# A change to a kernel

A Trainium2 kernel in raw Bass. Each change is traced through the code before it is run; then its result is given, and at the end why.

## The kernel

This version passes the check below. Parts that the changes do not touch are left out, as marked.

~~~python
import concourse.bass as bass
from concourse import mybir
from contextlib import ExitStack
def adaln_moe_program(nc, x, wqkvT, bias, woT, routerT, gate_up, down, cond, wmod,
                      rope, consts, token_ids, out):
    FP32, BF16, FP16 = mybir.dt.float32, mybir.dt.bfloat16, mybir.dt.float16
    I32, U32 = mybir.dt.int32, mybir.dt.uint32
    ACT, ALU, AX = mybir.ActivationFunctionType, mybir.AluOpType, mybir.AxisListType
    B, S, H = x.shape
    P = 128
    TPB = S // P
    HC = H // P
    NH = 16
    D = H // NH
    E, _, GU = gate_up.shape
    I = GU // 2
# ... lines 17 to 23 left out
    EW = HC * (GU + 1) + H
    EARLY = 32
    GRP = 8
    SCALE = 1.0 / float(D) ** 0.5
    EPS = 1e-5
    FAR = -3.0e38
# ... lines 30 to 36 stand in the diff
            return ctx.enter_context(nc.sbuf_tensor(name, shape, dt))
        def sem(name):
            return ctx.enter_context(nc.semaphore(name))
        arena = sb("arena", [P, E * EW])
        x_sb = sb("x_sb", [P, B * TPB, H])
        gbB = sb("gbB", [P, B, H])
        rows = sb("rows", [P, TPB, ROW])
        cst = sb("cst", [P, 4 * P + NH + E])
        ident = cst[:, 0:P]
        tok = sb("tok", [P, B * TPB + 1], I32)
        router_sb = sb("router_sb", [P, HC, E])
        zero_row = sb("zero_row", [P, ROW])
        expert_w = arena[:, :].rearrange("p (e w) -> p e w", w=EW)
        NXE = 8
        stage = sb("stage", [P, NXE * (ROW + 5) + 2 * HC * CAP + 6 * I + 2 * CAP + NACC * H])
        def region(whole, at, limit):
            cur = [at]
            def take(shape, dt=FP32, parts=P):
                n = 1
                for d in shape:
                    n *= d
                w = n * (2 if dt in (BF16, FP16) else 4) // 4
                v = whole[0:parts, cur[0]:cur[0] + w]
                cur[0] += w
                assert cur[0] <= limit
                v = v if dt == FP32 else v.bitcast(dt)
                names = "abcde"[:len(shape)]
                if len(shape) == 1:
                    return v
                return v.rearrange("p (" + " ".join(names) + ") -> p " + " ".join(names), **dict(zip(names, shape)))
            return take
        ffn = region(stage, 0, stage.shape[1])
        xe = ffn([NXE, ROW])
        xeT = ffn([2, HC * CAP])
# ... lines 71 to 73 left out
        hidT = ffn([2, CAP], parts=I)
# ... lines 75 to 78 left out
        scratch = region(arena, EARLY * EW, E * EW)
        probT = scratch([2, 4 * SC])
        v_aug = scratch([TPB, NH, 32])
        qT = scratch([NH // 2, S], FP16)
        h1T = scratch([HC, S])
        xn = scratch([TPB, H])
        rope1 = scratch([TPB, 2 * H])
        rope2 = scratch([2 * H])
        q_split = scratch([TPB, NH, 4, D], FP16)
        k_split = scratch([TPB, NH, 4, D], FP16)
        att_sb = scratch([2, 512])
        att_tok = scratch([TPB, H])
        attT = scratch([HC, S])
        wqkv_sb = scratch([HC, 3 * H])
# ... lines 93 to 99 stand in the diff
        before = region(arena, at, at + NH * S // 4)
        bias_p = before([3, P], BF16, parts=4 * H // P)
        at += NH * S // 4 + HC * S + TPB * H + (TPB + 1) * 2 * H + TPB * NH * 4 * D
        before = region(arena, at, at + 8 * H)
# ... lines 104 to 110 stand in the diff
        sent = early([TPB, ROW])
        sent_idx = early([TPB, K], U32)
        ident16 = early([P], FP16)
        identb = early([P], BF16)
# ... lines 115 to 117 left out
        onesb = sb("onesb", [P, P], BF16)[:, :]
        pickb = early([NH, P], BF16)
        ones3 = early([P], BF16, parts=3)
        bias3 = early([4 * H], BF16, parts=3)
        condT = sb("condT", [P, 4, HC, B])
# ... lines 123 to 128 stand in the diff
        rmax = sb("rmax", [P, TPB, NH])
        negr = early([TPB, NH])
        neg2 = early([TPB, P // NH, NH], BF16)
        negT = early([S], BF16)
        rden = sb("rden", [P, TPB, NH])
        logit = early([TPB, E])
        logit_rep = early([TPB, E])
        top8 = sb("top8", [P, TPB, K])
        exp8 = sb("exp8", [P, TPB, K])
        sum8 = sb("sum8", [P, TPB])
        sel = early([TPB, E], BF16)
        seen = early([TPB + 1, E], BF16)
        code = early([2, TPB, E])
        code8 = sb("code8", [P, TPB, K])
        slot_idx = sb("slot_idx", [P, TPB, K], U32)
        bank = [ctx.enter_context(nc.psum_tensor(f"bank{i}", [P, 512], FP32)) for i in range(8)]
# ... lines 145 to 150 stand in the diff
        s_w2 = sem("wo_and_router_loaded")
        s_w = sem("attn_weights_loaded")
        s_bias = sem("bias_loaded")
        s_b3 = sem("bias3_moved")
        s_md = sem("mod_stored")
        s_mb = sem("mod_broadcast")
# ... lines 157 to 160 left out
        vch = sem("vector_chain")
# ... lines 162 to 164 left out
        g_zv = sem("v_zeroed")
        s_ct = sem("cond_loaded")
        s_m0 = sem("wmod_front_loaded")
        a_tanh = sem("tanh_cond")
# ... lines 169 to 175 stand in the diff
        v_var1 = sem("variance1_ready")
        a_rs1 = sem("rstd1_guess")
# ... lines 178 to 184 stand in the diff
        a_vaug = sem("v_ready")
        p_qkT = sem("qkT_in_banks")
        v_qT = sem("qT_ready")
        a_kT = sem("kT_ready")
        p_s1 = sem("scores_for_max")
# ... lines 190 to 198 left out
        v_att = sem("att_normalised")
# ... lines 200 to 236 left out
        part = arena[:, 0:NACC * B * TPB * H].rearrange("p (a b t h) -> p a b t h", a=NACC, b=B, t=TPB)
# ... lines 238 to 243 left out
        def back_bank(what, alt):
            return bank[{"attT": (6, 3), "o": (7, 1), "h2T": (0, 2), "router": (7, 1)}[what][alt]]
        def tiles(ts):
            return slice(ts[0], ts[-1] + 1)
        def rope_part(t, n):
            return (rope1[:, t, n * H:(n + 1) * H].rearrange("p (h o d) -> p h o d", h=NH, o=1)
                    .broadcast_to([P, NH, 2, D]))
# ... lines 251 to 253 left out
            def link(ins):
                n[0] += 1
                ins.then_inc(chain, 1)
                eng.wait_ge(chain, n[0])
            def clear():
                eng.sem_clear(chain)
                n[0] = 0
            return link, clear
        @block.sync
# ... lines 263 to 281 stand in the diff
            def load_experts(e0, n, s):
                some = bass.ds(e0, n)
                for k in range(HC):
                    sp.dma_start(expert_w[:, some, k * (GU + 1):k * (GU + 1) + GU],
                                 gate_up[some, k * P:(k + 1) * P, :].rearrange("e p f -> p e f")).then_inc(s, 16)
                sp.dma_start(expert_w[0:I, some, HC * (GU + 1):EW],
                             down[some, :, :].rearrange("e i h -> i e h")).then_inc(s, 16)
            sp.wait_ge(s_zero, 1)
            def fill_slots(n):
                sp.dma_start(slot_rows[n * 1024:(n + 1) * 1024, :].rearrange("(e c) r -> c e r", c=CAP),
# ... lines 292 to 302 stand in the diff
                sp.dma_start(sums[a].rearrange("(n p) h -> p n h", p=P),
                             zero_row[:, None, 0:H].broadcast_to([P, ACCROWS // P, H])).then_inc(s_fill, 16)
            for e0 in range(0, EARLY, GRP):
                load_experts(e0, GRP, s_ew)
            sp.wait_ge(v_slot, B * TPB)
            load_experts(EARLY, GRP, s_lw[0])
            sp.wait_ge(g_scat, 16 * K * B * TPB)
            def load_slots(i, j, first):
                e = GRP * i + j
                if not first:
                    sp.wait_ge(v_meta, e - GRP + 1)
                    sp.wait_ge(p_xeT, e - GRP + 1)
                sp.dma_start(xe[:, j, :], slot_rows.rearrange("(e c) r -> c e r", c=CAP)[:, e, :]).then_inc(xe_ld[j], 16)
            for j in range(GRP):
                load_slots(0, j, True)
            def load_eight(i, s, first_expert, every):
                for j in range(GRP):
                    load_slots(i, j, False)
                    if s is not None and j % every == 0:
                        load_experts(first_expert + 2 * j // every, 2, s)
            load_eight(1, s_lw[1], EARLY + GRP, 2)
            with sp.Fori(2, 6) as i:
                load_eight(i, s_lw[2], EARLY + GRP + 4 * i, 4)
            with sp.Fori(6, E // GRP) as i:
                load_eight(i, None, None, None)
            for a in range(NACC):
                sp.wait_ge(added[a], 16 * adds_before(E, a))
                for b in range(B):
                    sp.dma_start(part[:, a, b, :, :],
                                 sums[a][b * S:(b + 1) * S, :].rearrange("(t p) h -> p t h", p=P)
                                 ).then_inc(sum_ld[a][b], 16)
            for b in range(B):
                sp.wait_ge(v_out, b + 1)
                sp.dma_start(out[b].rearrange("(t p) h -> p t h", p=P), x_sb[:, bass.ts(b, TPB), :]).then_inc(s_out, 16)
            sp.wait_ge(s_out, 16 * B)
        @block.gpsimd
        def _(pool):
            link, clear = linker(pool, gch)
            nc.gpsimd.memset(ones3, 1.0)
            pool.wait_ge(s_bias, 16)
            link(nc.gpsimd.tensor_copy(bias_p[:, 0, :], bias_f[:, 0, :]))
            link(nc.gpsimd.tensor_tensor(bias_f[:, 1, :], bias_f[:, 0, :], bias_p[:, 0, :], ALU.subtract))
            link(nc.gpsimd.tensor_copy(bias_p[:, 1, :], bias_f[:, 1, :]))
# ... lines 346 to 359 stand in the diff
            nc.gpsimd.memset(v_aug[:, :, :, D:D + 1], 1.0)
            nc.gpsimd.tensor_copy(identb, ident)
            nc.gpsimd.tensor_copy(maskb, cst[:, P:2 * P]).then_inc(g_csts, 1)
            nc.gpsimd.tensor_copy(maskTb, cst[:, 2 * P:3 * P])
            nc.gpsimd.tensor_copy(prefixb, cst[:, 3 * P:4 * P])
            nc.gpsimd.tensor_copy(pickb[:, :, :], cst[:, 4 * P:4 * P + NH, None].broadcast_to([P, NH, P])).then_inc(g_csts, 1)
            pool.wait_ge(s_w2, 32)
            def router_columns(e0, e1):
                for k in range(HC):
# ... lines 369 to 373 left out
            def beside_last_attention(n):
# ... lines 375 to 377 left out
                elif n in (5, 6):
                    pool.wait_ge(p_pv, 4 * c + n - 2)
                elif n == 7:
                    pool.wait_ge(p_attq, TPB * B)
                elif n == 8:
                    pool.wait_ge(p_attT, B)
                elif n == 9:
                    pool.wait_ge(p_o, B)
                elif n == 10:
                    pool.wait_ge(p_attT, B + 1)
                elif n == 11:
                    pool.wait_ge(v_x2, B)
            def beside(b, n):
# ... lines 391 to 394 left out
                elif n == 2:
                    pool.wait_ge(p_s2, 12 * c + 10)
                elif n == 3:
                    pool.wait_ge(p_s2, 12 * c + 12)
                elif n == 4:
                    pool.wait_ge(p_pv, 4 * c + 4)
                elif n == 5:
                    pool.wait_ge(p_attq, TPB * c + TPB)
                elif n == 6:
                    pool.wait_ge(p_s1, 12 * it + 2)
                elif n == 7:
                    pool.wait_ge(p_o, it)
                elif n == 8:
                    pool.wait_ge(p_s1, 12 * it + 5)
                elif n == 9:
                    pool.wait_ge(v_x2, it)
                elif n == 10:
                    pool.wait_ge(v_max, 12 * it + 4)
                elif n == 11:
                    pool.wait_ge(p_s1, 12 * it + 6)
                elif n == 12:
                    pool.wait_ge(v_max, 12 * it + 6)
                elif n == 13:
                    pool.wait_ge(p_log, it)
                elif n == 14:
# ... lines 420 to 422 left out
            def scatter(b):
# ... lines 424 to 432 left out
                for t in range(TPB):
                    pool.wait_ge(v_slot, TPB * b + t + 1)
                    for k in range(K):
                        if b < B - 2:
                            beside(b, K * t + k)
                        elif b == B - 2:
# ... lines 439 to 448 left out
            def add_expert(e):
# ... lines 450 to 453 left out
                pool.indirect_dma_start(
                    sums[a], bass.IndirectOffsetOnAxis(ap=meta[:, j, 2:3].bitcast(U32), axis=0),
                    ye[:, j % NACC, :], None, bounds_check=ACCROWS - 1, oob_is_err=True,
                    compute_op=ALU.add).then_inc(added[a], 16)
# ... lines 458 to 460 left out
        def _(act):
            link, clear = linker(act, ach)
            act.wait_ge(s_ct, 16)
            nc.scalar.activation(condT[:, 1, :, :], condT[:, 0, :, :], ACT.Tanh, scale=0.5).then_inc(a_tanh, 1)
            nc.scalar.preload_act_table_set("natural_log_exp_and_others")
            def rstd_guess(rs):
                link(nc.scalar.activation(rs[:, 1, :], rs[:, 0, :], ACT.Ln))
                return nc.scalar.activation(rs[:, 2, :], rs[:, 1, :], ACT.Exp, scale=-0.5)
            act.wait_ge(v_var1, 1)
            rstd_guess(rs1[:, :, 0:TPB]).then_inc(a_rs1, 1)
            act.wait_ge(v_modT, 1)
            def front(it):
                act.wait_ge(p_xnT, it + 1)
                for k in range(HC):
                    nc.scalar.activation(h1T[:, k, :], bank[3][:, k * S:(k + 1) * S], ACT.Identity,
                                         bias=modT[:, k, bass.ts(it, 1)], scale=modT[:, 2 + k, bass.ts(it, 1)]).then_inc(a_h1T, 1)
            def high(it, t):
                act.wait_ge(v_rope, TPB * it + t + 1)
                nc.scalar.activation(q_split[:, t, :, 0:2, :], rope_part(t, 0), ACT.Copy).then_inc(a_hi, 1)
                nc.scalar.activation(k_split[:, t, :, 0::2, :], rope_part(t, 1), ACT.Copy).then_inc(a_hi, 1)
            def softmax(b, it):
                n = 0
                for g in range(4):
                    if g >= 2:
                        act.wait_ge(p_pv, 4 * b + g - 1)
                    for part in range(3):
                        act.wait_ge(p_s2, 12 * b + n + 1)
                        dst = probT[:, g % 2, part * 512:(part + 1) * 512]
                        nc.scalar.activation(dst, bank[4 + n % 3][:, :], ACT.Exp, scale=SCALE).then_inc(a_exp, 1)
                        n += 1
                    if it is not None and g in (1, 2):
                        high(it, g - 1)
                    if g >= 2:
                        half = g - 2
# ... lines 495 to 501 stand in the diff
                act.wait_ge(p_qkT, 4 * it + 2 * t + 2)
                src = bank16[(0, 3)[t]].rearrange("p (g q) -> p g q", q=P)
                for half in range(2):
                    r = slice(64 * half, 64 * half + 64)
                    nc.scalar.activation(kz[r, half::2, t * P:(t + 1) * P], src[r, :, :], ACT.Copy).then_inc(a_kT, 1)
            def att_copy(ts, n, alt):
                act.wait_ge(p_attT, n)
                q = slice(ts[0] * P, (ts[-1] + 1) * P)
                nc.scalar.activation(attT[:, :, q], back_bank("attT", alt)[:, :].rearrange("p (k q) -> p k q", k=HC)[:, :, q],
                                     ACT.Copy).then_inc(a_attT, 1)
# ... lines 512 to 514 left out
            def h2_copy(ts, n, alt):
                act.wait_ge(p_h2T, n)
                q = slice(ts[0] * P, (ts[-1] + 1) * P)
                nc.scalar.activation(h2T[:, :, q], back_bank("h2T", alt)[:, :].rearrange("p (k q) -> p k q", k=HC)[:, :, q],
                                     ACT.Copy).then_inc(a_h2T, 1)
            def exp_sums(ts, n):
                act.wait_ge(v_top, n)
                for t in ts:
                    nc.scalar.activation(exp8[:, t, :], top8[:, t, :], ACT.Exp, bias=rows[:, t, H:H + 1],
                                         accum_out=sum8[:, t:t + 1]).then_inc(a_sum, 1)
# ... lines 525 to 543 stand in the diff
            def one_round(it, more):
                softmax(it - 1, it)
                v_copy(it)
                k_copy(it, 0)
# ... lines 548 to 570 left out
            def expert_steps(i, j, first, last):
                s = GRP * i + j
                if not last:
# ... lines 574 to 576 left out
                    nc.scalar.activation(xeT[:, j % 2, :], bank[j % 2][:, 0:HC * CAP], ACT.Copy).then_inc(a_xeT, 1)
                if not (first and j < 1) and not (last and j > 0):
# ... lines 579 to 583 left out
                    nc.scalar.activation(tanhg[:, q % 2, :], bank[2 + q % 2][:, 0:I], ACT.Tanh, scale=0.5).then_inc(a_tg, 1)
                    if not first:
                        act.wait_ge(v_ye, s - GRP + (j == 0))
                    nc.scalar.activation(gatew[:, q:q + 1], bank[2 + q % 2][:, GU:GU + 1], ACT.Exp,
                                         bias=meta[:, q, 0:1]).then_inc(a_w, 1)
                if not (first and j < 2) and not (last and j > 1):
# ... lines 590 to 593 left out
                    nc.scalar.activation(hidT[:, q % 2, :], bank[4 + q % 2][0:I, 0:CAP], ACT.Copy).then_inc(a_hidT, 1)
# ... lines 595 to 601 left out
        @block.tensor
        def _(pe):
            mm = nc.tensor.matmul
            def keep_warm(n, idle=bank[0]):
# ... lines 606 to 612 stand in the diff
                for k in range(HC):
# ... lines 614 to 628 stand in the diff
                pe.wait_ge(v_xn, it + 1)
                for t in range(TPB):
                    for k in range(HC):
                        last = nc.tensor.transpose(bank[3][:, k * S + t * P:k * S + (t + 1) * P],
                                                   xn[:, t, k * P:(k + 1) * P], ident)
                last.then_inc(p_xnT, 1)
            def qkv(it, t, what=(0, 1)):
                pe.wait_ge(a_h1T, HC * (it + 1))
                for n in what:
# ... lines 638 to 646 stand in the diff
                    pe.wait_ge(a_vaug, it + 1)
                for src, bk in ((q_split, (1, 2)[t]), (k_split, (0, 3)[t])):
                    flat = src[:, t, :, :, :].rearrange("p h a c -> p (h a c)")
                    for g in range(NH // 2):
                        last = nc.tensor.transpose(bank16[bk][:, g * P:(g + 1) * P], flat[:, g * P:(g + 1) * P], ident16)
                    last.then_inc(p_qkT, 1)
            def scores_for_max(it, n0, n1, b):
                for n in range(n0, n1):
                    g, i0, nh, qt = chunks[n]
                    if n in (0, 4):
                        pe.wait_ge(v_qT, TPB * it + qt + 1)
                        pe.wait_ge(a_kT, 2 * (TPB * it + qt + 1))
                    heads = groups[g][i0:i0 + nh]
# ... lines 660 to 667 stand in the diff
                       start=True, stop=False, skip_group_check=True)
                    for i, h in enumerate(heads):
                        last = mm(view[:, i, :], qT[:, h // 2, qt * P:(qt + 1) * P], kz[:, h, 0:w],
                                  start=False, stop=i == len(heads) - 1, skip_group_check=True)
                    last.then_inc(p_s1, 1)
# ... lines 673 to 678 left out
            def attend(b):
                pe.wait_ge(a_negT, b + 1)
                n = 0
                def pv(g):
# ... lines 683 to 687 left out
                    for kt in range(TPB):
                        for i, h in enumerate(groups[g]):
# ... lines 690 to 692 left out
                            last = mm(bank[7][32 * i:32 * i + 32, c + kt * P:c + S], v_aug[:, kt, h, :], src,
                                      start=kt == 0, stop=kt == TPB - 1, skip_group_check=True)
                    last.then_inc(p_pv, 1)
                for g in range(4):
                    for heads, kt in ((groups[g][0:2], 0), (groups[g][2:4], 0), (groups[g], 1)):
                        bk = bank[4 + n % 3]
# ... lines 699 to 702 left out
                        mm(view[:, :, 0:P], identb, maskTb[:, None, :].broadcast_to([P, len(heads), P]),
                           start=True, stop=False, skip_group_check=True)
                        for i, h in enumerate(heads):
                            mm(view[:, i, :], kz[:, h, kt * P:(kt + 1) * P], qT[:, h // 2, kt * P:S],
                               start=False, stop=False, skip_group_check=True)
                            last = mm(view[:, i, :], pickb[:, h, :], negT[:, kt * P:S],
# ... lines 709 to 714 left out
            def att_transposes(b):
                pe.wait_ge(a_att, 2 * b + 2)
                for t in range(TPB):
                    for g in range(4):
                        last = nc.tensor.transpose(bank[4 + t][:, g * P:(g + 1) * P],
                                                   att_sb[:, g // 2, (g % 2) * S + t * P:(g % 2) * S + (t + 1) * P], ident)
                    last.then_inc(p_attq, 1)
            def out_transposes(b, ts, alt):
                for t in ts:
                    pe.wait_ge(v_att, TPB * b + t + 1)
                    for k in range(HC):
                        last = nc.tensor.transpose(back_bank("attT", alt)[:, k * S + t * P:k * S + (t + 1) * P],
                                                   att_tok[:, t, k * P:(k + 1) * P], ident)
                last.then_inc(p_attT, 1)
            def o_proj(ts, n, alt):
                pe.wait_ge(a_attT, n)
                for t in ts:
                    dst = back_bank("o", alt)[:, t * H:(t + 1) * H]
                    for k in range(HC):
                        mm(dst, attT[:, k, t * P:(t + 1) * P], wo_sb[:, k, :], start=k == 0, stop=False)
                    last = mm(dst, ones3, bias3[:, 3 * H:4 * H], start=False, stop=True)
                last.then_inc(p_o, 1)
            def h2_transposes(ts, n, alt):
                pe.wait_ge(v_h2, n)
                for t in ts:
                    for k in range(HC):
                        last = nc.tensor.transpose(back_bank("h2T", alt)[:, k * S + t * P:k * S + (t + 1) * P],
                                                   rows[:, t, k * P:(k + 1) * P], ident)
                last.then_inc(p_h2T, 1)
            def router(ts, n, alt):
                pe.wait_ge(a_h2T, n)
                for t in ts:
                    for k in range(HC):
                        last = mm(back_bank("router", alt)[:, t * E:(t + 1) * E], h2T[:, k, t * P:(t + 1) * P],
                                  router_sb[:, k, :], start=k == 0, stop=k == HC - 1)
                last.then_inc(p_log, 1)
            def ranks(ts, n, alt):
                pe.wait_ge(v_sel, n)
                for t in ts:
                    dst = back_bank("router", alt)[:, 256 + t * E:256 + (t + 1) * E]
                    mm(dst, prefixb, sel[:, t, :], start=True, stop=False)
                    last = mm(dst, onesb, seen[:, t, :], start=False, stop=True)
                last.then_inc(p_cum, 1)
            def one_round(it, more):
# ... lines 759 to 764 left out
                scores_for_max(it, 0, 2, b)
                o_proj(ALL, it, 0)
                scores_for_max(it, 2, 5, b)
                if more:
                    front(it + 1)
                    keep_warm(4)
                    qkv(it + 1, 0)
                else:
                    keep_warm(12)
                scores_for_max(it, 5, 7, b)
                keep_warm(2)
                h2_transposes(ALL, it, 0)
                scores_for_max(it, 7, 8, b)
                router(ALL, it, 0)
                scores_for_max(it, 8, 11, b)
                if more:
                    qkv(it + 1, 1, (0,))
                else:
                    keep_warm(6)
                ranks(ALL, it, 0)
                scores_for_max(it, 11, 12, b)
                if more:
                    qkv(it + 1, 1, (1,))
                keep_warm(4 if more else 8)
# ... lines 789 to 813 stand in the diff
            attend(B - 1)
            att_transposes(B - 1)
            for t in ALL:
                out_transposes(B - 1, (t,), t)
                o_proj((t,), B + t, t)
            for t in ALL:
                keep_warm(4)
# ... lines 821 to 825 left out
            keep_warm(7)
            pe.wait_ge(g_rcol, HC)
            pe.wait_ge(s_ew, 16 * 3 * EARLY // GRP)
            def expert_steps(i, j, first, last_):
                s = GRP * i + j
                if not last_:
# ... lines 832 to 834 left out
                    for k in range(HC):
                        last = nc.tensor.transpose(bank[j % 2][:, k * CAP:(k + 1) * CAP], xe[:, j, k * P:(k + 1) * P], ident)
                    last.then_inc(p_xeT, 1)
                if not (first and j < 1) and not (last_ and j > 0):
# ... lines 839 to 843 left out
                    for k in range(HC):
                        last = mm(bank[2 + q % 2][:, 0:GU + 1], xeT[:, q % 2, k * CAP:(k + 1) * CAP],
                                  expert_w[:, s - 1, k * (GU + 1):(k + 1) * (GU + 1)], start=k == 0, stop=k == HC - 1)
                    last.then_inc(p_gu, 1)
                if not (first and j < 2) and not (last_ and j > 1):
# ... lines 849 to 852 left out
                    nc.tensor.transpose(bank[4 + q % 2][0:I, 0:CAP], hid[:, q % 2, :], ident).then_inc(p_hidT, 1)
                if not (first and j < 3):
# ... lines 855 to 858 left out
                    mm(bank[6 + q % 2][:, 0:H], hidT[:, q % 2, :], expert_w[0:I, s - 3, HC * (GU + 1):EW],
# ... lines 860 to 865 left out
            pe.wait_ge(g_rcol, 2 * HC)
# ... lines 867 to 879 left out
        def _(dve):
# ... lines 881 to 884 left out
            link(V.scalar_tensor_tensor(condT[:, 2, :, :], condT[:, 1, :, :], 1.0, condT[:, 0, :, :], ALU.add, ALU.mult))
            V.tensor_scalar(condT[:, 3, :, :], condT[:, 2, :, :], 0.5, None, ALU.mult).then_inc(v_silu, 1)
            def statistics(n0, n1):
                for n in range(n0, n1):
                    link(V.bn_stats(stats[:, n, :], x_sb[:, n, :]))
                for n in range(n0, n1):
                    link(V.bn_aggr(mv1[:, n, :], stats[:, n, :]))
                V.tensor_scalar(rs1[:, 0, n0:n1], mv1[:, n0:n1, 1], EPS, None, ALU.add).then_inc(v_var1, 1)
            def refine(rs):
                link(V.scalar_tensor_tensor(rs[:, 1, :], rs[:, 2, :], -0.5, rs[:, 2, :], ALU.mult, ALU.mult))
                link(V.tensor_tensor(rs[:, 1, :], rs[:, 1, :], rs[:, 0, :], ALU.mult))
# ... lines 896 to 915 stand in the diff
                    ins = V.tensor_scalar(xn[:, t, :], x_sb[:, n, :], mv1[:, n, 0:1], rs1[:, 3, bass.ts(n, 1)],
                                          ALU.subtract, ALU.mult)
                    if t == TPB - 1:
                        ins.then_inc(v_xn, 1)
                    else:
                        link(ins)
            def rope_tile(it, t):
                dve.wait_ge(p_qkv, TPB * it + t + 1)
                qk = bank[1 + t][:, :]
# ... lines 925 to 927 left out
                cos = rope_sb[:, t, 0, None, :].broadcast_to([P, heads, D])
                sin = rope_sb[:, t, 1, :].rearrange("p (i two) -> p i two", two=2)
                link(V.tensor_tensor(rope1[:, t, :].rearrange("p (m d) -> p m d", d=D),
                                     qk.rearrange("p (m d) -> p m d", d=D), cos, ALU.mult))
                for o in range(2):
                    link(V.tensor_tensor(r2[:, :, :, o], pairs[:, :, :, 1 - o],
                                         sin[:, None, :, o].broadcast_to([P, heads, D // 2]), ALU.mult))
                V.tensor_tensor(rope1[:, t, :], rope1[:, t, :], rope2, ALU.add).then_inc(v_rope, 1)
# ... lines 936 to 941 left out
            def q_copy(it, t):
                dve.wait_ge(p_qkT, 4 * it + 2 * t + 1)
                src = bank16[(1, 2)[t]].rearrange("p (g q) -> p g q", q=P)
                V.tensor_copy(qT[:, :, t * P:(t + 1) * P], src).then_inc(v_qT, 1)
            def maxima(it, n0, n1):
                for n in range(n0, n1):
                    g, i0, nh, qt = chunks[n]
                    par, half = g // 2, g % 2
                    dve.wait_ge(p_s1, 12 * it + n + 1)
                    w = (qt + 1) * P
                    src = bank[4 + n % 3][:, 0:nh * w].rearrange("p (h k) -> p h k", k=w)
                    h0 = par + 8 * half + 2 * i0
                    V.tensor_reduce(rmax[:, qt, h0:h0 + 2 * nh - 1:2], src, AX.X, ALU.max).then_inc(v_max, 1)
            def split_maxima(it):
                dve.wait_ge(v_max, 12 * (it + 1))
                link(V.tensor_scalar(negr[:, :, :], rmax[:, :, :], -1.0, None, ALU.mult))
                link(V.tensor_copy(neg2[:, :, 0, :], negr[:, :, :]))
                V.tensor_tensor(neg2[:, :, 1, :], negr[:, :, :], neg2[:, :, 0, :], ALU.subtract).then_inc(v_neg, 1)
            def attention_out(b):
                for t in range(TPB):
                    dve.wait_ge(p_attq, TPB * b + t + 1)
                    src = bank[4 + t][:, :].rearrange("p (m c) -> p m c", c=32)
                    link(V.reciprocal(rden[:, t, :], src[:, :, D]))
                    dst = att_tok[:, t, :].rearrange("p (m par d) -> p par m d", par=2, d=D)
                    V.tensor_tensor(dst, src[:, :, 0:D].rearrange("p (par m) d -> p par m d", par=2),
                                    rden[:, t, :].rearrange("p (par m o) -> p par m o", par=2, o=1).broadcast_to([P, 2, NH // 2, D]),
                                    ALU.mult).then_inc(v_att, 1)
            def residual(b, ts, n, alt):
                dve.wait_ge(p_o, n)
                dve.wait_ge(s_mb, 32)
                for_all = tiles(ts)
                xb = x_sb[:, bass.ds(TPB * b + ts[0], len(ts)), :]
                link(V.tensor_tensor(r2[:, for_all, :], back_bank("o", alt)[:, :].rearrange("p (t h) -> p t h", t=TPB)[:, for_all, :],
                                     mrow(b, 0, ts), ALU.mult))
                link(V.tensor_tensor(xb, xb, r2[:, for_all, :], ALU.add))
                for t in ts:
                    link(V.bn_stats(stats[:, t, :], x_sb[:, TPB * b + t, :]))
                for t in ts:
                    link(V.bn_aggr(mv2[:, t, :], stats[:, t, :]))
                V.tensor_scalar(rs2[:, 0, for_all], mv2[:, for_all, 1], EPS, None, ALU.add).then_inc(v_x2, 1)
            def hidden_rows(b, ts, n):
# ... lines 983 to 985 left out
                refine(rs2[:, :, a])
                for t in ts:
                    link(V.tensor_scalar(r2[:, t, :], x_sb[:, TPB * b + t, :], mv2[:, t, 0:1], rs2[:, 3, t:t + 1],
                                         ALU.subtract, ALU.mult))
                link(V.tensor_tensor(r2[:, a, :], r2[:, a, :], mrow(b, 2, ts), ALU.mult))
                V.tensor_tensor(rows[:, a, 0:H], r2[:, a, :], mrow(b, 1, ts), ALU.add).then_inc(v_h2, 1)
            def picks(ts, n, alt):
# ... lines 993 to 997 left out
                V.tensor_scalar(rows[:, a, H:H + 1], top8[:, a, 0:1], -1.0, None, ALU.mult).then_inc(v_top, 1)
# ... lines 999 to 1001 left out
                for t in ts:
                    if t + 1 < TPB:
                        link(last)
                        last = V.tensor_tensor(seen[:, t + 1, :], seen[:, t, :], sel[:, t, :], ALU.add)
                last.then_inc(v_sel, 1)
                dve.wait_ge(v_sel, n)
            def slots(b, ts, n, alt):
# ... lines 1009 to 1011 left out
                link(V.scalar_tensor_tensor(code[:, 0, a, :], rank, float(CAP), sel[:, a, :], ALU.is_le, ALU.mult))
                base = cst[:, None, 4 * P + NH:4 * P + NH + E].broadcast_to([P, len(ts), E])
                V.scalar_tensor_tensor(code[:, 1, a, :], rank, -1.0, base, ALU.mult, ALU.add).then_inc(v_rank, 1)
                dve.wait_ge(v_rank, n + 1)
                link(V.tensor_tensor(code[:, 0, a, :], code[:, 0, a, :], code[:, 1, a, :], ALU.mult))
                if len(ts) == TPB:
                    link(V.tensor_tensor(seen[:, 0, :], seen[:, TPB - 1, :], sel[:, TPB - 1, :], ALU.add))
# ... lines 1019 to 1022 left out
                for t in ts:
                    V.tensor_scalar(slot_idx[:, t, :], code8[:, t, :], -1.0, float(BIGSLOT), ALU.mult, ALU.add).then_inc(v_slot, 1)
# ... lines 1025 to 1028 left out
            def link(ins):
                chain_count[0] += 1
                plain_link(ins)
            def clear():
                chain_count[0] = 0
                plain_clear()
            r2 = rope2.rearrange("p (t h) -> p t h", t=TPB)
# ... lines 1036 to 1062 stand in the diff
                b = it - 1
                rope_tile(it, 0)
                rope_tile(it, 1)
                low(it, 0)
# ... lines 1067 to 1069 left out
                q_copy(it, 0)
                attention_out(b)
                q_copy(it, 1)
                maxima(it, 0, 2)
                residual(b, ALL, it, 0)
                maxima(it, 2, 4)
                hidden_rows(b, ALL, it)
                maxima(it, 4, 8)
                picks(ALL, it, 0)
                maxima(it, 8, 12)
# ... lines 1080 to 1096 left out
            def expert_steps(i, j, first, last_):
# ... lines 1098 to 1103 left out
                if not (first and j < 1) and not (last_ and j > 0):
                    q = (j - 1) % GRP
                    gu = bank[2 + q % 2]
# ... lines 1107 to 1109 left out
                    link(V.scalar_tensor_tensor(hid0[:, q % 2, :], tanhg[:, q % 2, :], 1.0, gu[:, 0:I], ALU.add, ALU.mult))
                    V.scalar_tensor_tensor(hid[:, q % 2, :], hid0[:, q % 2, :], 0.5, gu[:, I:GU],
                                           ALU.mult, ALU.mult).then_inc(v_hid, 1)
                if not (first and j < 3):
# ... lines 1114 to 1118 left out
                    V.tensor_scalar(ye[:, q % NACC, :], bank[6 + q % 2][:, 0:H], gatew[:, q:q + 1], meta[:, q, 1:2],
                                    ALU.mult, ALU.mult).then_inc(v_ye, 1)
# ... lines 1121 to 1148 left out
def kernel(**inputs):
# ... lines 1150 to 1154 left out
    B, S, H = a["attn_x"].shape
    D, P, E, CAP = 16, 128, a["ffn_router_weight"].shape[0], 128
# ... lines 1157 to 1162 left out
    rope = np.stack([cos, sin], 1).astype(f32)
# ... lines 1164 to 1172 left out
    token_ids = (r[:, None] + P * np.arange(B * S // P + 1)[None, :]).astype(np.int32)
# ... lines 1174 to 1194 left out
~~~

## The check

Each version is built for the chip and then run in the instruction-level simulator with its race detector on. The run must end, and the outputs must be finite and agree with the reference within bounds. A version can fail by a data race, a semaphore race, a deadlock, NaN or inf, wrong values, a read of memory that it has not written, or a refusal by the build. The simulator fills memory that was never written with NaN and refuses most reads of bytes that still belong to an earlier tile.

## Change 1, to the kernel above

~~~diff
--- before.py
+++ after.py
@@ -30,7 +30,7 @@
     BIGSLOT = 2 * SLOTS
     slot_rows = nc.dram_tensor("slot_rows", [SLOTS, ROW], FP32, kind="Internal").ap()
     sums = [nc.dram_tensor(f"sum{a}", [ACCROWS, H], FP32, kind="Internal").ap() for a in range(NACC)]
-    mod_dram = nc.dram_tensor("mod_rows", [B, 6 * H], FP32, kind="Internal").ap()
+    mod_dram = nc.dram_tensor("mod_rows", [B, 4 * H], FP32, kind="Internal").ap()
     ctx = ExitStack()
     with ctx:
         def sb(name, shape, dt=FP32):
@@ -93,7 +93,6 @@
         wo_sb = scratch([HC, H])
         modB = scratch([B, 3 * H])
         h2T = scratch([HC, S])
-        mod_sb = scratch([6 * H], parts=B)
         before = region(arena, EARLY * EW, EARLY * EW + 2 * 4 * SC)
         wmod_sb = before([HC, 6 * H])
         at = EARLY * EW + 2 * 4 * SC + TPB * NH * 32
@@ -104,7 +103,9 @@
         bias_f = before([2, P], parts=4 * H // P)
         at += 2 * 512
         before = region(arena, at, at + 4 * H)
-        mod_t = before([2, 2, H], parts=B)
+        mod_cols = before([B, 4 * HC])
+        mod_t = before([2, B, 2 * HC])
+        mod_rows = before([P], parts=B * 4 * HC)
         early = region(stage, 0, stage.shape[1])
         rope_sb = sb("rope_sb", [P, TPB, 2, D])
         kz = sb("kz", [P, NH, S], FP16)
@@ -123,6 +124,8 @@
         modT = sb("modT", [P, 4, B])
         stats = sb("stats", [P, B * TPB, 6])
         mv1 = sb("mv1", [P, B * TPB, 2])
+        neg_mean = sb("neg_mean", [P, B * TPB])
+        dump = h2T
         rs1 = sb("rs1", [P, 4, B * TPB])
         mv2 = sb("mv2", [P, TPB, 2])
         rs2 = sb("rs2", [P, 4, TPB])
@@ -145,6 +148,7 @@
         bank16 = [b[:, :].bitcast(FP16) for b in bank]
         bankb = [b[:, :].bitcast(BF16) for b in bank]
         s_c = sem("consts_loaded")
+        s_rt = sem("rope_and_tokens_loaded")
         s_m = sem("wmod_loaded")
         s_x0 = sem("first_x_loaded")
         s_x = sem("x_loaded")
@@ -169,7 +173,9 @@
         v_silu = sem("silu_ready")
         p_mod = sem("mod_in_banks")
         a_mod = sem("mod_rows_copied")
-        v_mod = sem("mod_ready")
+        v_mod = sem("mod_columns_ready")
+        p_modR = sem("mod_rows_in_bank")
+        a_stat = sem("statistics_of_batch")
         p_modT = sem("modT_in_bank")
         v_modT = sem("modT_ready")
         g_bias = sem("bias_split")
@@ -178,7 +184,8 @@
         v_xn = sem("xn_ready")
         p_xnT = sem("xnT_in_bank")
         a_h1T = sem("h1T_ready")
-        p_qkv = sem("qkv_in_banks")
+        p_qkv = sem("qk_in_bank")
+        p_v = sem("v_in_bank")
         v_rope = sem("rope_ready")
         a_hi = sem("high_parts_ready")
         v_split = sem("split_ready")
@@ -263,19 +270,19 @@
         def _(sp):
             wm = wmod.rearrange("(k p) n -> p k n", p=P)
             xr = x.rearrange("b (t p) h -> p (b t) h", p=P)
+            sp.dma_start(x_sb[:, 0:TPB, :], xr[:, 0:TPB, :]).then_inc(s_x0, 16)
             sp.dma_start(condT[:, 0, :, :], cond).then_inc(s_ct, 16)
+            sp.dma_start(wmod_sb[:, :, 0:2 * H], wm[:, :, 0:2 * H]).then_inc(s_m0, 16)
             sp.dma_start(bias_f[:, 0, :], bias).then_inc(s_bias, 16)
-            sp.dma_start(x_sb[:, 0:TPB, :], xr[:, 0:TPB, :]).then_inc(s_x0, 16)
-            sp.dma_start(wmod_sb[:, :, 0:2 * H], wm[:, :, 0:2 * H]).then_inc(s_m0, 16)
             sp.dma_start(cst[:, :], consts).then_inc(s_c, 16)
-            sp.dma_start(tok[:, :], token_ids).then_inc(s_c, 16)
-            sp.dma_start(rope_sb[:, :, :, :], rope.rearrange("(t p) a d -> p t a d", p=P)).then_inc(s_c, 16)
+            sp.dma_start(wqkv_sb, wqkvT.rearrange("(k p) n -> p k n", p=P)).then_inc(s_w, 16)
+            sp.dma_start(rope_sb[:, :, :, :], rope.rearrange("(t p) a d -> p t a d", p=P)).then_inc(s_rt, 16)
+            sp.dma_start(tok[:, :], token_ids).then_inc(s_rt, 16)
+            sp.dma_start(x_sb[:, TPB:, :], xr[:, TPB:, :]).then_inc(s_x, 16)
             sp.wait_ge(g_bias, 1)
             for third in range(3):
                 sp.dma_start(bias3[third:third + 1, :].rearrange("c (k n) -> c k n", n=P),
                              bias_p[:, third, :]).then_inc(s_b3, 16)
-            sp.dma_start(wqkv_sb, wqkvT.rearrange("(k p) n -> p k n", p=P)).then_inc(s_w, 16)
-            sp.dma_start(x_sb[:, TPB:, :], xr[:, TPB:, :]).then_inc(s_x, 16)
             sp.dma_start(wmod_sb[:, :, 2 * H:], wm[:, :, 2 * H:]).then_inc(s_m, 16)
             sp.dma_start(wo_sb, woT.rearrange("(k p) n -> p k n", p=P)).then_inc(s_w2, 16)
             sp.dma_start(router_sb[:, :, :], routerT.rearrange("(k p) n -> p k n", p=P)).then_inc(s_w2, 16)
@@ -292,11 +299,11 @@
                              zero_row[:, None, :].broadcast_to([P, 8, ROW])).then_inc(s_fill, 16)
             for n in range(2):
                 fill_slots(n)
-            sp.wait_ge(v_mod, 1)
-            sp.dma_start(mod_dram[:, 2 * H:], mod_sb[:, 2 * H:]).then_inc(s_md, 16)
+            sp.wait_ge(a_mod, 1)
+            sp.dma_start(mod_dram.rearrange("b (n p) -> (b n) p", p=P), mod_rows[:, :]).then_inc(s_md, 16)
             sp.wait_ge(s_md, 16)
-            sp.dma_start(modB, mod_dram[None, :, 2 * H:5 * H].broadcast_to([P, B, 3 * H])).then_inc(s_mb, 16)
-            sp.dma_start(gbB[:, :, :], mod_dram[None, :, 5 * H:6 * H].broadcast_to([P, B, H])).then_inc(s_mb, 16)
+            sp.dma_start(modB, mod_dram[None, :, H:4 * H].broadcast_to([P, B, 3 * H])).then_inc(s_mb, 16)
+            sp.dma_start(gbB[:, :, :], mod_dram[None, :, 0:H].broadcast_to([P, B, H])).then_inc(s_mb, 16)
             for n in range(2, 8):
                 fill_slots(n)
             for a in range(NACC):
@@ -346,14 +353,16 @@
             link(nc.gpsimd.tensor_tensor(bias_f[:, 0, :], bias_f[:, 1, :], bias_p[:, 1, :], ALU.subtract))
             nc.gpsimd.tensor_copy(bias_p[:, 2, :], bias_f[:, 0, :]).then_inc(g_bias, 1)
             link(nc.gpsimd.memset(zero_row[:, :], 0.0))
-            pool.wait_ge(s_c, 48)
+            pool.wait_ge(s_rt, 32)
             nc.gpsimd.tensor_copy(zero_row[:, H + 2:H + 3].bitcast(I32), tok[:, B * TPB:B * TPB + 1]).then_inc(s_zero, 1)
             def fresh_rows(b):
                 nc.gpsimd.memset(rows[:, :, H + 3:H + 4], 0.0)
                 nc.gpsimd.tensor_copy(rows[:, :, H + 2:H + 3].bitcast(I32),
                                       tok[:, TPB * b:TPB * (b + 1)].rearrange("p (t o) -> p t o", o=1)).then_inc(g_free, 1)
             fresh_rows(0)
-            nc.gpsimd.memset(kz[:, :, :], 0.0)
+            pool.wait_ge(v_xn, 1)
+            nc.gpsimd.memset(kz[:, :, :].bitcast(FP32), 0.0)
+            pool.wait_ge(s_c, 16)
             nc.gpsimd.tensor_copy(ident16, ident)
             nc.gpsimd.memset(v_aug, 0.0).then_inc(g_zv, 1)
             pool.wait_ge(g_zv, 1)
@@ -495,7 +504,7 @@
                         act.wait_ge(p_pv, 4 * b + 2 * half + 2)
                         nc.scalar.activation(att_sb[:, half, :], bank[7][:, :], ACT.Copy).then_inc(a_att, 1)
             def v_copy(it):
-                act.wait_ge(p_qkv, TPB * (it + 1))
+                act.wait_ge(p_v, TPB * (it + 1))
                 nc.scalar.activation(v_aug[:, :, :, 0:D], bank[3][:, :].rearrange("p (t h d) -> p t h d", t=TPB, h=NH),
                                      ACT.Copy).then_inc(a_vaug, 1)
             def k_copy(it, t):
@@ -525,19 +534,32 @@
             def negs(it):
                 act.wait_ge(p_negT, it + 1)
                 nc.scalar.activation(negT, bankb[0][:, 0:S], ACT.Copy).then_inc(a_negT, 1)
+            def statistics(n0, n1):
+                for n in range(n0, n1):
+                    link(nc.scalar.activation(dump[:, n % TPB, :], x_sb[:, n, :], ACT.Identity, scale=1.0 / H,
+                                              accum_out=mv1[:, n, 0:1]))
+                link(nc.scalar.activation(neg_mean[:, n0:n1], mv1[:, n0:n1, 0], ACT.Copy, scale=-1.0 / float(H) ** 0.5))
+                for n in range(n0, n1):
+                    last = nc.scalar.activation(dump[:, n % TPB, :], x_sb[:, n, :], ACT.Square, scale=1.0 / float(H) ** 0.5,
+                                                bias=neg_mean[:, n:n + 1], accum_out=mv1[:, n, 1:2])
+                    if n < n1 - 1:
+                        link(last)
+                last.then_inc(a_stat, 1)
             front(0)
+            act.wait_ge(s_x, 16)
+            statistics(2 * TPB, 3 * TPB)
             act.wait_ge(v_var1, 2)
             rstd_guess(rs1[:, :, TPB:2 * TPB]).then_inc(a_rs1, 1)
             high(0, 0)
             high(0, 1)
-            act.wait_ge(p_mod, 1)
-            for n in range(1, 3):
-                nc.scalar.activation(mod_sb[:, n * 512:(n + 1) * 512], bank[5 + n][0:B, :], ACT.Copy).then_inc(a_mod, 1)
             act.wait_ge(g_csts, 1)
             v_copy(0)
             k_copy(0, 0)
             k_copy(0, 1)
             front(1)
+            statistics(3 * TPB, B * TPB)
+            act.wait_ge(p_modR, 1)
+            nc.scalar.activation(mod_rows[:, :], bank[7][0:B * 4 * HC, P:2 * P], ACT.Copy).then_inc(a_mod, 1)
             negs(0)
             act.wait_ge(v_var1, 3)
             rstd_guess(rs1[:, :, 2 * TPB:]).then_inc(a_rs1, 1)
@@ -606,7 +628,7 @@
                 for _ in range(n):
                     mm(idle[:, :], onesb, onesb[:, None, :].broadcast_to([P, 4, P]), start=True, stop=True)
             pe.wait_ge(v_ones, 1)
-            keep_warm(13)
+            keep_warm(10)
             pe.wait_ge(v_silu, 1)
             pe.wait_ge(s_m0, 16)
             for n in range(4):
@@ -614,15 +636,19 @@
                     last = mm(bank[4][:, n * B:(n + 1) * B], wmod_sb[:, k, n * P:(n + 1) * P], condT[:, 3, k, :],
                               start=k == 0, stop=k == HC - 1)
             last.then_inc(p_modT, 1)
-            keep_warm(6)
-            pe.wait_ge(s_c, 48)
-            def mod_rows():
+            pe.wait_ge(s_c, 16)
+            def mod_columns(n0, n1):
                 pe.wait_ge(s_m, 16)
-                for n in range(1, 3):
+                for n in range(n0, n1):
+                    c = (n - 4 + HC) % (4 * HC)
                     for k in range(HC):
-                        last = mm(bank[5 + n][0:B, :], condT[:, 3, k, :], wmod_sb[:, k, n * 512:(n + 1) * 512],
+                        last = mm(bank[7][:, c * B:(c + 1) * B], wmod_sb[:, k, n * P:(n + 1) * P], condT[:, 3, k, :],
                                   start=k == 0, stop=k == HC - 1)
                 last.then_inc(p_mod, 1)
+            def mod_transpose():
+                pe.wait_ge(v_mod, 1)
+                nc.tensor.transpose(bank[7][0:B * 4 * HC, P:2 * P], mod_cols.rearrange("p b n -> p (b n)"),
+                                    ident).then_inc(p_modR, 1)
             def front(it):
                 if not isinstance(it, int) or it > 0:
                     pe.wait_ge(a_kT, 2 * TPB * it)
@@ -638,9 +664,9 @@
                     dst, c0, c1 = ((bank[1 + t][:, :], 0, 2 * H), (bank[3][:, t * H:(t + 1) * H], 2 * H, 3 * H))[n]
                     for k in range(HC):
                         mm(dst, h1T[:, k, t * P:(t + 1) * P], wqkv_sb[:, k, c0:c1], start=k == 0, stop=False)
-                    last = mm(dst, ones3, bias3[:, c0:c1], start=False, stop=True)
-                if 1 in what:
-                    last.then_inc(p_qkv, 1)
+                    if isinstance(it, int) and it == 0 and t == 0:
+                        pe.wait_ge(s_b3, 48)
+                    mm(dst, ones3, bias3[:, c0:c1], start=False, stop=True).then_inc((p_qkv, p_v)[n], 1)
             def split_transposes(it, t):
                 pe.wait_ge(v_split, TPB * it + t + 1)
                 if t == 1:
@@ -660,8 +686,6 @@
                     bk = bank[4 + n % 3]
                     if n >= 3:
                         pe.wait_ge(v_max, 12 * it + n - 2)
-                    elif b is None and n == 2:
-                        pe.wait_ge(a_mod, 2)
                     w = (qt + 1) * P
                     view = bk[:, 0:len(heads) * w].rearrange("p (h k) -> p h k", k=w)
                     mm(view[:, :, w - P:w], identb, maskb[:, None, :].broadcast_to([P, len(heads), P]),
@@ -789,25 +813,31 @@
                 neg_transposes(it)
                 keep_warm(3, bank[4])
             front(0)
-            keep_warm(10)
+            keep_warm(2)
             pe.wait_ge(s_w, 16)
-            pe.wait_ge(s_b3, 48)
-            qkv(0, 0)
-            qkv(0, 1)
-            mod_rows()
-            keep_warm(4)
-            pe.wait_ge(s_w2, 32)
+            qkv(0, 0, (0,))
+            qkv(0, 1, (0,))
+            qkv(0, 0, (1,))
+            qkv(0, 1, (1,))
+            mod_columns(4, 8)
             pe.wait_ge(g_csts, 1)
             split_transposes(0, 0)
             split_transposes(0, 1)
+            mod_columns(8, 12)
             scores_for_max(0, 0, 3, None)
             front(1)
             scores_for_max(0, 3, 6, None)
-            qkv(1, 0)
-            scores_for_max(0, 6, 12, None)
-            qkv(1, 1)
+            qkv(1, 0, (0,))
+            scores_for_max(0, 6, 9, None)
+            mod_transpose()
+            qkv(1, 0, (1,))
+            scores_for_max(0, 9, 12, None)
+            qkv(1, 1, (0,))
             pe.wait_ge(g_csts, 2)
             neg_transposes(0)
+            qkv(1, 1, (1,))
+            pe.wait_ge(s_w2, 32)
+            pe.wait_ge(a_mod, 1)
             with pe.Fori(1, B - 1) as it:
                 one_round(it, True)
             one_round(B - 1, False)
@@ -896,20 +926,24 @@
                 link(V.scalar_tensor_tensor(rs[:, 3, :], rs[:, 1, :], 1.5, rs[:, 2, :], ALU.add, ALU.mult))
             dve.wait_ge(s_x0, 16)
             statistics(0, TPB)
-            dve.wait_ge(p_modT, 1)
-            modv = bank[4][:, 0:4 * B].rearrange("p (n b) -> p n b", b=B)
-            link(V.tensor_copy(modT[:, 0:2, :], modv[:, 0:2, :]))
-            V.tensor_scalar(modT[:, 2:4, :], modv[:, 2:4, :], 1.0, None, ALU.add).then_inc(v_modT, 1)
             dve.wait_ge(a_rs1, 1)
             refine(rs1[:, :, 0:TPB])
-            def modulation_rows():
-                dve.wait_ge(a_mod, 2)
-                link(V.tensor_scalar(mod_sb[:, 4 * H:5 * H], mod_sb[:, 4 * H:5 * H], 1.0, None, ALU.add))
-                g = mod_sb[:, 2 * H:].rearrange("p (n h) -> p n h", h=H)[:, 0::3, :]
+            def modulation_front():
+                dve.wait_ge(p_modT, 1)
+                modv = bank[4][:, 0:4 * B].rearrange("p (n b) -> p n b", b=B)
+                link(V.tensor_copy(modT[:, 0:2, :], modv[:, 0:2, :]))
+                V.tensor_scalar(modT[:, 2:4, :], modv[:, 2:4, :], 1.0, None, ALU.add).then_inc(v_modT, 1)
+            def modulation_columns():
+                dve.wait_ge(p_mod, 2)
+                link(V.tensor_copy(mod_cols, bank[7][:, 0:B * 4 * HC].rearrange("p (n b) -> p b n", b=B)))
+                cb = mod_cols[:, :, 3 * HC:4 * HC]
+                link(V.tensor_scalar(cb, cb, 1.0, None, ALU.add))
+                g = mod_cols[:, :, 0:2 * HC]
                 link(V.tensor_scalar(mod_t[:, 0, :, :], g, 0.0, 2.0, ALU.is_ge, ALU.mult))
                 link(V.tensor_scalar(mod_t[:, 0, :, :], mod_t[:, 0, :, :], 1.0, None, ALU.subtract))
                 link(V.scalar_tensor_tensor(mod_t[:, 1, :, :], g, -1.0, g, ALU.mult, ALU.max))
-                V.scalar_tensor_tensor(g, mod_t[:, 1, :, :], 0.25, mod_t[:, 0, :, :], ALU.max, ALU.mult).then_inc(v_mod, 1)
+                V.scalar_tensor_tensor(g, mod_t[:, 1, :, :], 0.25, mod_t[:, 0, :, :], ALU.max,
+                                       ALU.mult).then_inc(v_mod, 1)
             def normalise(it):
                 for t in range(TPB):
                     n = TPB * it + t
@@ -1036,27 +1070,29 @@
             def mrow(b, n, ts):
                 return modB[:, bass.ts(b, 1), n * H:(n + 1) * H].broadcast_to([P, len(ts), H])
             normalise(0)
+            modulation_front()
             V.memset(seen[:, :, :], 0.0).then_inc(v_rank, 1)
             dve.wait_ge(v_rank, 1)
             link(V.memset(neg2[:, :, :, :], 0.0))
-            dve.wait_ge(s_c, 48)
             dve.wait_ge(s_x, 16)
             statistics(TPB, 2 * TPB)
-            dve.wait_ge(a_rs1, 2)
-            refine(rs1[:, :, TPB:2 * TPB])
+            dve.wait_ge(s_c, 16)
+            dve.wait_ge(s_rt, 32)
             rope_tile(0, 0)
             rope_tile(0, 1)
             low(0, 0)
             low(0, 1)
+            q_copy(0, 0)
+            dve.wait_ge(a_rs1, 2)
+            refine(rs1[:, :, TPB:2 * TPB])
             normalise(1)
-            q_copy(0, 0)
             q_copy(0, 1)
             maxima(0, 0, 4)
-            modulation_rows()
-            maxima(0, 4, 6)
-            maxima(0, 6, 12)
+            modulation_columns()
+            dve.wait_ge(a_stat, 2)
+            V.tensor_scalar(rs1[:, 0, 2 * TPB:], mv1[:, 2 * TPB:, 1], EPS, None, ALU.add).then_inc(v_var1, 1)
+            maxima(0, 4, 12)
             split_maxima(0)
-            statistics(2 * TPB, B * TPB)
             dve.wait_ge(a_rs1, 3)
             refine(rs1[:, :, 2 * TPB:])
             def one_round(it, more):
~~~

### Trace

1. The hunks in diff order.
 - `mod_dram` shrinks to `[B, 4 * H]`.
 - `mod_sb` is removed. `mod_cols`, `mod_t` and `mod_rows` go into one `before` region of `arena`.
 - `neg_mean` is new, and `dump = h2T`.
 - Semaphores `s_rt`, `p_modR`, `a_stat` and `p_v` are new, and `p_qkv` now counts q and k only.
 - The SP loads are reordered; `mod_rows` is stored after `a_mod`; the `modB` and `gbB` column ranges change.
 - Pool waits on `s_rt`, `v_xn` and `s_c`, and clears `kz` as FP32.
 - ACT: `v_copy` waits on `p_v`, `statistics` is added, and one `mod_rows` copy reads `bank[7]`.
 - PE: `mod_columns` and `mod_transpose` use `bank[7]`; qkv increments per part; the old `a_mod` wait moves.
 - DVE: `modulation_front` and `modulation_columns` are added, the variance of later batches comes from ACT, and q_copy/refine are reordered.

2. Sizes. The kernel function gives D = 16, and NH = 16, so H = 256 and HC = 2. `(0, 3)[t]` gives TPB = 2, so S = 256. B comes from `x.shape`, and its value is not in the printed lines. `bank[7][0:B * 4 * HC, ...]` uses 8B partitions, so B up to 16 fits.

3. Column order of the modulation. With `c = (n - 4 + HC) % (4 * HC)`, n = 4, 5 go to c = 2, 3; n = 6..9 go to 4..7; n = 10, 11 go to 0, 1. The gates are therefore columns 0..3, and the scale is 6, 7, which is `3 * HC:4 * HC`. `modB` from `H:4 * H` holds gate, shift, scale, as `mrow` 0, 1, 2 expect, and `gbB` takes `0:H`. The transpose makes row b*8+n, which matches `"b (n p) -> (b n) p"`. The values are right.

4. `bank[7]`. Columns 0..8B-1 hold the products and P..2P-1 hold the transpose. DVE waits `p_mod` 2, which is both calls; PE waits `v_mod` before the transpose; ACT waits `p_modR`; PE waits `a_mod` 1 before the rounds whose pv writes this bank. The Trainium skill says that engines must be kept apart by bank and quadrant, and these waits do that.

5. Statistics on ACT. Identity with scale 1/H accumulates the mean. `neg_mean` is -mean/sqrt(H), so the sum of Square is the variance. Each step is linked before its reader. Does the second call overwrite `dump` under the first? The linked Ln in `rstd_guess` stands between them on a FIFO engine. `h2T` has its first real write in a round, on ACT too. `v_var1` gets 1, 2, 3 from DVE, and DVE's third follows `a_stat` 2. The ACT read of `x_sb` waits on `s_x`. Closed.

6. Does qkv still order its banks? `p_qkv` and `p_v` each receive one increment per t. `rope_tile` waits 2*it+t+1 and `v_copy` waits 2*(it+1); both agree. `qkv(1, 0, (0,))` rewrites `bank[1]` after PE has passed `v_qT` 1 in scores chunk 0, and `qkv(1, 1, (0,))` rewrites `bank[2]` after `v_qT` 2 at n = 4. `bank[3]` is gated by `a_h1T`. The bias rows wait on `s_b3` before their first use.

7. Can the startup stall? `modulation_columns` needs `p_mod` 2, which PE gives before `scores_for_max(0, 0, 3, None)`. `a_stat` 2 needs ACT past `front(1)`, which needs `p_xnT` 2, given after chunk 2. `front(1)` on PE needs `v_xn` 2, which DVE gives before `maxima`. `scores_for_max(0, 6, 9, None)` needs `v_max` 6, given once `a_stat` has come. `mod_transpose` needs `v_mod`, already given. No cycle appears. On SP, `g_bias` depends only on `s_bias`, and `s_zero` on `s_rt`, both issued earlier.

8. Removed waits. Pool's and DVE's `s_c` 48 becomes `s_c` 16 plus `s_rt` 32 where tables, rope or tokens are read; `zero_row` and `rows` read only `tok` and wait on `s_rt`. The `kz` bitcast keeps an even width. Closed.

9. Where do the new scratch tiles lie? After `bias_f`, `at` is the start of `att_sb`; `at += 2 * 512` skips the whole of `att_sb` (1024 words). The region of `4 * H` = 1024 words is therefore `att_tok` (512 words) followed by `attT` (512 words). `mod_cols` takes 8B words, `mod_t` 8B, and `mod_rows` 128 words from 16B. With B = 8 that is words 128..255, and with B = 16 it is 256..383. In both cases `mod_rows` lies inside `att_tok`. The removed `mod_sb` was its own scratch tile, so its store had no such neighbour.

10. Who touches those bytes later? `attention_out(b)` writes `att_tok[:, t, :]` on all 128 partitions, first in round it = 1. The earlier reader is `sp.dma_start(mod_dram.rearrange("b (n p) -> (b n) p", p=P), mod_rows[:, :]).then_inc(s_md, 16)`. Is that DMA read finished before the DVE write? `s_md` is awaited by SP alone in the printed code. SP then issues the two loads that raise `s_mb`, and DVE's printed wait on it, `dve.wait_ge(s_mb, 32)`, stands in `residual`. DVE's round runs `attention_out(b)`, `q_copy(it, 1)`, `maxima(it, 0, 2)`, then `residual(b, ALL, it, 0)`, so the wait comes after the write.

11. Does another chain close it? `attention_out` waits `p_attq`, which comes from `att_transposes` and, behind it, `attend`, `a_negT` and PE's `pe.wait_ge(a_mod, 1)`. That last wait proves the ACT copy into `mod_rows` is done, not that the store has read it: the same `a_mod` only permits SP to issue the DMA. The Trainium skill on DMA says a transfer's data is settled only when the full semaphore count has arrived. `s_w2` belongs to earlier loads, and the later SP fills reach only Pool's scatter. Lines 1067 to 1069 and 760 to 764 are left out; nothing printed there orders the store.

12. `mod_cols` and `mod_t` in the same bytes are safe: their users are DVE and the PE transpose, and DVE reaches `attention_out` through PE's later increments. Only the DMA reader is loose.

13. Weighing. Layout, counts, banks and startup order hold. What remains is the store of `mod_rows` read by a DMA while DVE may write `att_tok` over it. In time the store is likely to be long over, so the values might come out right, but a race detector that asks for an order should find none. The forecast is a data race in SBUF.

Verdict before the run: it fails with a data race (chance of passing: 23 in 100).

### Result

The version failed with a data race.

~~~text
RaceCondition: Single-core race (core 0)
WRITE(arena) without proper synchronization with prior op READ(arena) that updates mod_stored to 16, but this WRITE only waited on mod_stored >= 0. The prior op is SDMA packets on HWDGE queue of SP (qSPDynamicHW) engines 0,1,2,3,4,5,6,7,8,9,10,11,12,13,14,15 (#17 on engine 0).
Prior Instruction I-72 :  SP DMACopy wait:S[mod_rows_copied]>=1 out=[dt.float32@mod_rows_set:[[128, 32], [1, 128]]] in=[dt.float32@arena_set+31360:[[41088, 32], [1, 128]]] queue=qSPDynamicHW mode=Copy oob_is_err=True cce_op=AluOpType.bypass single_packet=False ant_dge_precooked=True  update:S[mod_stored]+=16
Current Instruction I-3876 : DVE TensorTensor wait:S[vector_chain]>=10 out=[dt.float32@arena_set+31296:[[41088, 128], [16, 2], [32, 8], [1, 16]]] in=[dt.float32@bank4_set:[[512, 128], [32, 16], [1, 16]], dt.float32@rden_set:[[32, 128], [1, 16], [0, 16]]] op=AluOpType.mult  update:S[att_normalised]++1
~~~

## Trying a fix

Steps 10 and 11 found this: I-72 reads `mod_rows` at word 31360, 64 past the `att_tok` start at 31296 that DVE's I-3876 writes, having waited on `mod_stored >= 0`. DVE must wait for the full 16 before its first round; `dve.wait_ge(s_mb, 32)` in `residual` comes too late.

~~~diff
--- before.py
+++ after.py
@@ -1096,4 +1096,5 @@
             dve.wait_ge(a_rs1, 3)
             refine(rs1[:, :, 2 * TPB:])
+            dve.wait_ge(s_md, 16)
             def one_round(it, more):
                 b = it - 1
~~~

`s_md` receives only the store's 16, so the wait orders the whole read before any `attention_out`. The store needs `a_mod`, reached through `v_mod`, which DVE has already given, and SP's earlier waits need only Pool work from startup, so no cycle appears. `bias_p`, the similar DMA source, is covered by PE's `s_b3` wait ahead of `q_copy`. The remaining risk is a later fault in the rounds that this race hid. Chance of passing: 88 in 100.

The patched version passed the check.

The run confirms that DVE's wait on `s_md` orders the store's read before `att_tok` is written; the patched version was not run on a chip. The wait cures the fault. It gives up overlap between the store and the first round's DVE work ahead of `attention_out`. "DVE must wait for the full 16" is too strong: PE could wait on `s_md` where `pe.wait_ge(a_mod, 1)` stands, since `p_attq` would carry the order to DVE.

## Why change 1 failed

The rule comes from the Trainium skill's DMA page: only the full completion count shows that a DMA is finished. A wait on the copy that filled the source does not show it. Before the change the stored tile, `mod_sb`, was a `scratch` tile of its own.

A chip has no order here either, so `mod_dram` could receive attention values; that the store would still be reading its source that late is unlikely, and was not run.

The trace in hindsight. Steps 9 to 11 decided it. Step 9 tried B = 8 and 16; the message's 32 partitions give B = 4, hence words 64 to 191, still inside `att_tok`.

Step 11 gives a mark inexactly in "760 to 764 are left out": the mark reads 759 to 764. Its "the later SP fills reach only Pool's scatter" rested on left-out lines, as did step 6's `bank[2]` claim at n = 4, because `chunks` is not printed. The result settles step 11's doubt: no left-out wait ordered the store. The patched version keeps the overlay and passes, which bears out steps 3 to 8 and 12 in the simulator only. No second fault showed.

To carry over. When a change lays a tile that a DMA reads over a buffer used later, check that the later writer is ordered after the DMA's read, as by a wait, directly or through a chain, on the full count of that DMA's own completion semaphore; a wait on the producer that filled the tile does not cover the DMA's read.
